# A change to a kernel

A Trainium2 kernel in raw Bass. Each change is traced through the code before it is run; then its result is given, and at the end why.

## The inputs

The reference program's inputs, by name, type and shape:

~~~text
L0_attn_x: float32 [1, 2048, 128]
L0_attn_adaptive_scale: float32 [16]
L0_attn_Wq: float32 [1024, 128]
L0_attn_bq: float32 [1024]
L0_attn_Wk: float32 [1024, 128]
L0_attn_bk: float32 [1024]
L0_attn_Wv: float32 [1024, 128]
L0_attn_bv: float32 [1024]
L0_attn_Wo: float32 [128, 1024]
L0_attn_bo: float32 [128]
L0_attn_gamma: float32 [128]
L0_attn_beta: float32 [128]
L0_ffn_in_proj_w: float32 [384, 128]
L0_ffn_in_proj_b: float32 [384]
L0_ffn_out_w: float32 [128, 128]
L0_ffn_out_b: float32 [128]
L0_ffn_gate_w: float32 [8, 128]
L0_ffn_gate_b: float32 [8]
L0_ffn_w1: float32 [8, 512, 128]
L0_ffn_b1: float32 [8, 512]
L0_ffn_w2: float32 [8, 128, 512]
L0_ffn_b2: float32 [8, 128]
L0_ffn_ln1_g: float32 [128]
L0_ffn_ln1_b: float32 [128]
L0_ffn_ln2_g: float32 [128]
L0_ffn_ln2_b: float32 [128]
L1_attn_Wq: float32 [128, 128]
L1_attn_bq: float32 [128]
L1_attn_Wk: float32 [128, 128]
L1_attn_bk: float32 [128]
L1_attn_Wv: float32 [128, 128]
L1_attn_bv: float32 [128]
L1_ffn_w_router: float32 [128, 8]
L1_ffn_w1: float32 [8, 128, 256]
L1_ffn_w3: float32 [8, 128, 256]
L1_ffn_w2: float32 [8, 256, 128]
L1_ffn_sw1: float32 [128, 256]
L1_ffn_sw3: float32 [128, 256]
L1_ffn_sw2: float32 [256, 128]
~~~

## The kernel

This version passes the check below. Parts that the changes do not touch are left out, as marked.

~~~python
from contextlib import ExitStack
import concourse.bass as bass
from concourse import mybir
F32 = mybir.dt.float32
F32R = mybir.dt.float32r
BF16 = mybir.dt.bfloat16
F16 = mybir.dt.float16
ALU = mybir.AluOpType
ACT = mybir.ActivationFunctionType
AX_X = mybir.AxisListType.X
P = 128
N = 2048
D = 128
NT = N // P
BLK = 512
NB = N // BLK
TPB = BLK // P
H = 16
HD = 64
VW = 2 * HD + 1
# ... lines 21 to 36 left out
class Count:
    def __init__(self, i, times, plus):
        self.i, self.times, self.plus = i, times, plus
    def __add__(self, c):
        return Count(self.i, self.times, self.plus + c)
    def __sub__(self, c):
        return self + -c
    def __mul__(self, c):
        return Count(self.i, self.times * c, self.plus * c)
    def value(self):
        return self.i * self.times + self.plus
BASES = {}
def ge(eng, sem, value):
    if isinstance(value, Count):
        if not isinstance(value.i, int):
            key = (id(value.i), sem.name, value.times)
            if key not in BASES:
                register = eng.alloc_register(f"{sem.name}_base")
                eng.reg_mov(register, value.i * value.times)
                BASES[key] = eng.snap(register, donate=True)
            value = BASES[key] + value.plus
        else:
            value = value.value()
    if not (isinstance(value, int) and value <= 0):
        eng.wait_ge(sem, value)
def spread(ap, n):
    return ap.rearrange("p (o w) -> p o w", o=1).broadcast_to([P, n, ap.shape[1]])
def each(ap, w):
    return ap.rearrange("p (n o) -> p n o", o=1).broadcast_to([P, ap.shape[1], w])
class Norm:
    def __init__(self, ctx, nc, name):
        self.bn = ctx.enter_context(nc.semaphore(f"{name}_bn"))
        self.mv = ctx.enter_context(nc.semaphore(f"{name}_mv"))
# ... lines 70 to 72 left out
        sb = lambda what, w: ctx.enter_context(nc.sbuf_tensor(f"{name}_{what}", [P, w], F32))
        self.st = sb("stats", NT * 6)
        self.mean_var = sb("mean_var", NT * 2)
        self.ve, self.root, self.rstd, self.t = (sb(w, NT) for w in ("ve", "root", "rstd", "t"))
    def mean(self, t):
        return self.mean_var[:, 2 * t:2 * t + 1]
    def vector(self, dve, src, ready=None):
        for t in range(NT):
            if ready:
                ready(t)
            dve.bn_stats(self.st[:, 6 * t:6 * t + 6], src[:, t * D:(t + 1) * D]).then_inc(self.bn, 1)
# ... lines 84 to 90 left out
        dve.reciprocal(self.rstd[:, :], self.root[:, :]).then_inc(self.r, 1)
# ... lines 92 to 100 left out
    def scalar(self, act):
        act.wait_ge(self.var, 1)
        act.activation(self.root[:, :], self.ve[:, :], ACT.Sqrt).then_inc(self.sd, 1)
    def apply(self, dve, dst, src, t, done):
        dve.tensor_scalar(dst[:, t * D:(t + 1) * D], src[:, t * D:(t + 1) * D], self.mean(t),
                          self.rstd[:, t:t + 1], ALU.subtract, ALU.mult).then_inc(done, 1)
class Router:
    def __init__(self, ctx, nc, name):
        self.sem = ctx.enter_context(nc.semaphore(f"{name}_route"))
        self.ex = ctx.enter_context(nc.semaphore(f"{name}_route_exp"))
        sb = lambda what, w: ctx.enter_context(nc.sbuf_tensor(f"{name}_{what}", [P, w], F32))
        self.lg, self.pr, self.eq, self.one, self.rest, self.two, self.w = (
            sb(x, NT * E0) for x in ("logits", "probs", "eq", "first", "rest", "second", "combine"))
        self.m = sb("top", NT)
        self.order = ctx.enter_context(nc.sbuf_tensor(f"{name}_order", [P, NT * E0], F32))
# ... lines 116 to 122 left out
    def vector(self, dve, logits_psum, bias):
        v, m = self.v, self.m
        for e in range(E0):
            self.step(dve, dve.memset(v(self.order)[:, :, e], float(E0 - e)))
        if bias is None:
            self.step(dve, dve.tensor_copy(self.lg[:, :], logits_psum))
        else:
            self.step(dve, dve.tensor_tensor(v(self.lg), logits_psum.rearrange("p (t e) -> p t e", e=E0),
                                             spread(bias, NT), ALU.add))
        self.step(dve, dve.tensor_reduce(m[:, :], v(self.lg), AX_X, ALU.max))
        self.step(dve, dve.tensor_tensor(v(self.lg), v(self.lg), each(m[:, :], E0), ALU.subtract))
# ... lines 134 to 138 left out
        self.step(dve, dve.tensor_tensor(self.rest[:, :], self.pr[:, :], self.one[:, :], ALU.subtract))
        self.step(dve, dve.tensor_tensor(self.rest[:, :], self.rest[:, :], self.one[:, :], ALU.subtract))
        self.pick(dve, self.rest, self.two)
        self.step(dve, dve.tensor_tensor(self.one[:, :], self.one[:, :], self.two[:, :], ALU.add))
# ... lines 143 to 146 left out
        assert self.n == self.STEPS
# ... lines 148 to 157 left out
    LOGITS = E0 + 3
    STEPS = LOGITS + 3 + 5 + 2 + 5 + 5
def load_and_normalise(nc, K):
    ps, ident, xnT = K.ps, K.ident, K.xnT
    with ExitStack() as ctx:
        x = ctx.enter_context(nc.sbuf_tensor("x_in", [P, N], F32))
        xn = ctx.enter_context(nc.sbuf_tensor("xn_tok", [P, N], F32))
        norm = Norm(ctx, nc, "n_in")
        sem = lambda n: ctx.enter_context(nc.semaphore(n))
        x_loaded = [sem(f"x_loaded{b}") for b in range(NB)]
        zeroed, xn_ready, xn_turned, xnT_ready = sem("ident_zeroed"), sem("xn_ready"), sem("xn_turned"), sem("xnT_ready")
        block = ctx.enter_context(nc.Block())
        @block.sync
        def _(sp):
            for b in range(NB):
                sp.dma_start(x[:, b * BLK:(b + 1) * BLK].rearrange("p (t d) -> p t d", d=D),
                             K.x[b * BLK:(b + 1) * BLK, :].rearrange("(t p) d -> p t d", p=P)).then_inc(x_loaded[b], 16)
            sp.dma_start(K.cols[:, :], K.cols_dram).then_inc(K.consts_loaded, 16)
            sp.dma_start(K.rows[:, :], K.rows_dram.broadcast_to([P, NROW])).then_inc(K.consts_loaded, 16)
        @block.gpsimd
        def _(pool):
            pool.memset(ident[:, :], 0.0).then_inc(zeroed, 1)
            pool.wait_ge(zeroed, 1)
            pool.affine_select(out=ident[:, :], in_=ident[:, :], compare_op=ALU.not_equal, fill=1.0,
                               base=0, pattern=[[-1, P]], channel_multiplier=1).then_inc(K.ident_ready, 1)
# ... lines 183 to 195 left out
        def _(act):
            norm.scalar(act)
            for b in range(NB):
                act.wait_ge(xn_turned, TPB * (b + 1))
                act.activation(xnT[:, b * BLK:(b + 1) * BLK], ps[:, b, :], ACT.Copy).then_inc(xnT_ready, 1)
def blk(t, b):
    return t[:, b * BLK:(b + 1) * BLK]
def gate_of_first_block(nc, K):
    ps, ident, xnT = K.ps, K.ident, K.xnT
    with ExitStack() as ctx:
        sb = lambda n, w: ctx.enter_context(nc.sbuf_tensor(n, [P, w], F32))
        sem = lambda n: ctx.enter_context(nc.semaphore(n))
        wv, wo, gw = sb("f0_wv", D), sb("f0_wo", D), sb("f0_gate_w", E0)
        b2 = ctx.enter_context(nc.sbuf_tensor("f0_b2", [E0, D], F32))
        cT = ctx.enter_context(nc.sbuf_tensor("f0_combineT", [E0, N], F32))
# ... lines 211 to 215 left out
        hr = sb("f0_hidden", 8 * BLK)
        hs = sb("f0_hidden_weighted", 8 * BLK)
        norm1, norm2, router = Norm(ctx, nc, "f0_n1"), Norm(ctx, nc, "f0_n2"), Router(ctx, nc, "f0")
        loaded = sem("f0_loaded")
        w_loaded = [sem(f"f0_w_loaded{h}") for h in range(2)]
# ... lines 221 to 227 left out
        UE = NB * FT0
        block = ctx.enter_context(nc.Block())
        @block.sync
        def _(sp):
# ... lines 232 to 235 left out
            def weights(e, half):
                sp.dma_start(w1[half][:, :], K.f0_w1[e]).then_inc(w_loaded[half], 16)
                sp.dma_start(w2[half][:, :], K.f0_w2[e]).then_inc(w_loaded[half], 16)
                sp.dma_start(b1[half][:, :], K.f0_b1[e]).then_inc(w_loaded[half], 16)
            def weighting(e, half):
                sp.dma_start(cb[half][:, :], K.combine_dram[e].broadcast_to([P, N])).then_inc(w_loaded[half], 16)
# ... lines 242 to 254 left out
        def _(pe):
            pe.wait_ge(loaded, 64)
            for b in range(NB):
                pe.matmul(ps[:, b, :], wv[:, :], blk(xnT, b), start=True, stop=True).then_inc(v_mm, 1)
# ... lines 259 to 261 left out
            def turn(src, t, base, done):
                pe.transpose(ps[:, base + t // TPB, (t % TPB) * P:(t % TPB + 1) * P], src[:, t * P:(t + 1) * P],
                             ident[:, :]).then_inc(done, 1)
# ... lines 265 to 274 left out
            pe.wait_ge(router.sem, Router.STEPS)
# ... lines 276 to 286 left out
            def pair(i, first=False):
                base = i * (2 * UE)
                for half in range(2):
                    pe.wait_ge(w_loaded[half], i * 64 + 64)
                    for b in range(NB):
                        u0 = half * UE + b * FT0
                        for ft in range(FT0):
                            ge(pe, h_relu, base + (u0 + ft - FT0 + 1))
                            pe.matmul(ps[:, ft, :], w1[half][:, ft * P:(ft + 1) * P], blk(x1T, b),
                                      start=True, stop=True).then_inc(h_mm, 1)
                        if not (first and u0 == 0):
                            for ft in range(FT0):
                                out_product(base + (u0 - FT0 + ft), half if b else 1 - half, (b - 1) % NB, ft)
# ... lines 300 to 308 left out
        def _(act):
            def copy_out(dst, done, ready, base, w=P):
                for b in range(NB):
                    act.wait_ge(ready, TPB * (b + 1))
                    act.activation(blk(dst, b), ps[0:w, base + b, :], ACT.Copy).then_inc(done, 1)
            act.wait_ge(K.consts_loaded, 32)
            for b in range(NB):
                act.wait_ge(v_mm, b + 1)
                act.activation(blk(vT, b), ps[:, b, :], ACT.Identity, bias=K.col(C_VB)).then_inc(v_ready, 1)
# ... lines 318 to 322 left out
            def pair(i):
                base = i * (2 * UE)
                for half in range(2):
                    for b in range(NB):
                        for ft in range(FT0):
                            u = half * UE + b * FT0 + ft
                            act.wait_ge(h_mm, base + (u + 1))
                            ge(act, h_weighted, base + (u - 7))
                            act.activation(blk(hr, u % 8), ps[:, ft, :], ACT.Relu,
                                           bias=b1[half][:, ft:ft + 1]).then_inc(h_relu, 1)
# ... lines 333 to 341 left out
        def _(dve):
            dve.wait_ge(K.consts_loaded, 32)
            for b in range(NB):
                dve.wait_ge(o_mm, b + 1)
                dve.scalar_tensor_tensor(out=blk(r1T, b), in0=ps[:, NB + b, :], scalar=K.col(C_OUTB),
                                         in1=blk(xnT, b), op0=ALU.add, op1=ALU.add).then_inc(r1T_ready, 1)
            affine_norm(dve, K, norm1, r1, x1, r1_ready, x1_step, x1_ready, "ln1_g", "ln1_b")
            dve.wait_ge(logits_mm, 1)
            router.vector(dve, ps[:, 0, 0:NT * E0], K.row("gate_b"))
            def pair(i):
                base = i * (2 * UE)
                for half in range(2):
                    dve.wait_ge(w_loaded[half], i * 64 + 64)
                    for b in range(NB):
                        for ft in range(FT0):
                            u = half * UE + b * FT0 + ft
                            dve.wait_ge(h_relu, base + (u + 1))
                            ge(dve, y_mm, base + (u - 7))
# ... lines 360 to 368 left out
def affine_norm(dve, K, norm, src, dst, src_ready, step, done, g, b, count=0):
    norm.vector(dve, src, lambda t: dve.wait_ge(src_ready, t // TPB + 1))
    n = count
    for k in range(NB):
        for t in range(k * TPB, (k + 1) * TPB):
            norm.apply(dve, dst, src, t, step)
        n += TPB
        tiles = blk(dst, k).rearrange("p (t d) -> p t d", d=D)
        dve.wait_ge(step, n)
        dve.tensor_tensor(tiles, tiles, spread(K.row(g), TPB), ALU.mult).then_inc(step, 1)
        n += 1
        dve.wait_ge(step, n)
        dve.tensor_tensor(tiles, tiles, spread(K.row(b), TPB), ALU.add).then_inc(done, 1)
class Kit:
    def col(self, c):
        return self.cols[:, c:c + 1]
    def row(self, name):
        at, w = ROWS[name]
        return self.rows[:, at:at + w]
STEPS = NB * NT
LAG = 3
SB = 3
PBUF = 5
O_BANK = 3
M_BANK = 5
W_BANK = 7
# ... lines 395 to 408 stand in the diff
def lower_on_vector(mt):
    return mt in ON_VECTOR
def lower_count(k, on_vector):
    full, part = divmod(k, NT)
    n = sum(lower_on_vector(m) == on_vector for m in range(part))
    return full * (NV if on_vector else NT - NV) + n
def attention_of_first_block(nc, K):
    ps, ident, xnT, yT = K.ps, K.ident, K.xnT, K.yT
    bank = lambda b: ps[:, b, :]
    values = K.values[:, :].rearrange("p (t h w) -> p t h w", t=NT, h=H)
    with ExitStack() as ctx:
        sb = lambda n, w: ctx.enter_context(nc.sbuf_tensor(n, [P, w], F32))
        sem = lambda n: ctx.enter_context(nc.semaphore(n))
        wv, bv, v32 = sb("a0_wv", H * HD), sb("a0_bv", H * HD), sb("a0_v32", 4 * BLK)
# ... lines 423 to 427 left out
        def _(sp):
            sp.dma_start(wv[:, :], K.a0_wv).then_inc(loaded, 16)
            sp.dma_start(bv[:, :], K.a0_bv.broadcast_to([P, H * HD])).then_inc(loaded, 16)
        @block.tensor
        def _(pe):
            pe.wait_ge(loaded, 32)
            for u in range(UNITS):
                t, half = divmod(u, 2)
                ge(pe, v_sum, u - 7)
                pe.matmul(bank(u % 8), xnT[:, t * P:(t + 1) * P], blk(wv, half), start=True, stop=True).then_inc(v_mm, 1)
        def part(u, first):
            t, half = divmod(u, 2)
            return values[:, t, half * 8:half * 8 + 8, first:first + HD]
        def source(u):
            return blk(v32, u % 4).rearrange("p (h d) -> p h d", d=HD)
        @block.vector
        def _(dve):
            dve.memset(values[:, :, :, HD], 1.0).then_inc(ones, 1)
            dve.tensor_scalar(yT[:, :], xnT[:, :], K.col(C_BO), None, ALU.add).then_inc(ones, 1)
            dve.wait_ge(loaded, 32)
            for u in range(UNITS):
                dve.wait_ge(v_mm, u + 1)
                ge(dve, v_low, u - 3)
                dve.tensor_tensor(blk(v32, u % 4), bank(u % 8), blk(bv, u % 2), ALU.add).then_inc(v_sum, 1)
                if u:
                    dve.wait_ge(v_high, u)
                    dve.tensor_tensor(part(u - 1, HD + 1), source(u - 1), part(u - 1, 0), ALU.subtract).then_inc(v_low, 1)
            dve.wait_ge(v_high, UNITS)
            dve.tensor_tensor(part(UNITS - 1, HD + 1), source(UNITS - 1), part(UNITS - 1, 0), ALU.subtract).then_inc(v_low, 1)
# ... lines 457 to 459 left out
                act.wait_ge(v_sum, u + 1)
                act.activation(part(u, 0), source(u), ACT.Copy).then_inc(v_high, 1)
    with ExitStack() as ctx:
        sb = lambda n, w, dt=F32, p=P: ctx.enter_context(nc.sbuf_tensor(n, [p, w], dt))
        sem = lambda n: ctx.enter_context(nc.semaphore(n))
        two = lambda n, w, dt=F32: [sb(f"{n}{s}", w, dt) for s in range(2)]
# ... lines 466 to 476 stand in the diff
        o_low, o_sum, o_rz = sb("o_low", TPB * HD), sb("o_sum", TPB * HD), sb("o_rz", TPB)
        ctxt = sb("contexts", NT * P)
        ctxT = sb("contextsT", BLK)
        prob_high = prob[:, :].bitcast(BF16).rearrange("p (n two) -> p n two", two=2)[:, :, 1]
        O = ps[:, O_BANK:O_BANK + 2, 0:2 * VW].rearrange("p b (j w) -> p b j w", w=VW)
# ... lines 482 to 490 stand in the diff
            sem(n) for n in ("scored", "exp_done", "low_pool", "low_vector", "pv_done"))
        o_low_copied, o_free, o_summed, ctx_ready = sem("o_low_copied"), sem("o_free"), sem("o_summed"), sem("ctx_ready")
        o_rz_ready = sem("o_rz_ready")
        block = ctx.enter_context(nc.Block())
        class Half:
            def __init__(self, i, s, main=True, prep=True):
                self.i, self.s, self.main, self.prep = i, s, main, prep
                self.pair = Count(i, 1, 0)
                self.h = Count(i, 2, s) if main else Count(0, 0, -1)
                self.g = self.h + 1
                jobs = {}
                if prep:
                    jobs |= PROJ | ROWS_AT
                if main:
                    jobs |= TURN[s]
                if main and isinstance(i, int) and i == 0 and s == 0:
                    jobs = {k: j for k, j in jobs.items() if k not in TURN[0]}
                self.jobs = dict(sorted(jobs.items()))
                before = sorted(self.jobs)
                self.index = {k: n for n, k in enumerate(before)}
                self.weights = Count(i, 1, s) if main else Count(0, 0, 0)
                self.start = isinstance(i, int) and i == 0 and s == 0
                self.end = isinstance(i, int) and i == H // 2 - 1
# ... lines 514 to 522 stand in the diff
            body(Half(0, 1, main=False))
            for s in range(2):
                body(Half(0, s))
            with eng.Fori(1, H // 2 - 1) as i:
                BASES.clear()
                for s in range(2):
                    body(Half(i, s))
            BASES.clear()
            body(Half(H // 2 - 1, 0))
            body(Half(H // 2 - 1, 1, prep=False))
        def lower(eng, x, k, done):
            ge(eng, exp_done, x.h * STEPS + (k + 1))
            ge(eng, pv_done, x.h * STEPS + before(k, PBUF))
            eng.tensor_tensor(blk(prob_low, k % PBUF), blk(prob, k % PBUF), blk(prob_high, k % PBUF),
# ... lines 537 to 557 stand in the diff
                    load_wo(x.pair)
# ... lines 559 to 566 stand in the diff
            def pv(x, k):
                own = k >= 0
                h, s, k = (x.h, x.s, k) if own else (x.h - 1, 1 - x.s, k + STEPS)
                nb, mt = divmod(k, NT)
                if lower_on_vector(mt):
                    ge(pe, low_vector, h * (NB * NV) + lower_count(k + 1, True))
                else:
# ... lines 574 to 578 left out
                at = k % PBUF * BLK
                buf = lambda t, j: t[:, at + j * P:at + (j + 1) * P]
                v = v_head[s][:, mt * VW:(mt + 1) * VW]
                for j in range(TPB):
                    o = O[:, j // 2, j % 2, :]
                    pe.matmul(o, buf(prob_high, j), v, start=(mt == 0 and j % 2 == 0), stop=False, skip_group_check=True)
                    mm = pe.matmul(o[:, 0:HD + 1], buf(prob_low, j), v[:, 0:HD + 1], start=False, stop=(mt == NT - 1),
                                   skip_group_check=True)
                mm.then_inc(pv_done, 1)
            def job(x, k):
# ... lines 589 to 600 stand in the diff
                elif kind == "T":
                    ge(pe, ctx_ready, x.h * NB + (n + 1 if x.s else 0))
                    for j in range(TPB):
                        mm = pe.transpose(ps[:, W_BANK, j * P:(j + 1) * P],
                                          ctxt[:, (n * TPB + j) * P:(n * TPB + j + 1) * P], ident[:, :])
                    mm.then_inc(job_ready, 1)
                else:
                    ge(pe, wo_loaded, x.pair * 16 + 16 * x.s)
                    pe.matmul(bank(W_BANK), wo[:, :], ctxT[:, :], start=True, stop=True).then_inc(job_ready, 1)
            def body(x):
                cur, nxt = x.s, 1 - x.s
                for k in range(STEPS):
# ... lines 613 to 619 stand in the diff
                        m = slice(mt * P, (mt + 1) * P)
                        pe.matmul(bank(k % SB), k_stack[cur][:, m], blk(q_stack[cur], nb), start=True, stop=False)
                        pe.matmul(bank(k % SB), k_low[cur][0:HD + 1, m], blk(q_row[cur], nb)[0:HD + 1, :], start=False,
                                  stop=True).then_inc(scored, 1)
                    if k in x.jobs:
                        job(x, k)
                    if x.prep:
# ... lines 627 to 638 stand in the diff
                    for k in range(STEPS, STEPS + LAG):
                        pv(x, k - LAG)
            ge(pe, k_ones, 2)
            run(pe, body)
            for k in TURN[0]:
                job(tail(), k)
        @block.scalar
        def _(act):
            def low_contexts(h, nb):
                ge(act, pv_done, h * STEPS + (nb + 1) * NT)
                ge(act, o_free, h * NB + nb)
                act.activation(o_low[:, :].rearrange("p (b j w) -> p b j w", b=2, j=2), O[:, :, :, HD + 1:VW],
                               ACT.Copy).then_inc(o_low_copied, 1)
            def job(x, k):
                kind, n = x.jobs[k]
                if kind == "W":
# ... lines 655 to 670 stand in the diff
                                   scale=-1.0).then_inc(job_done, 1)
                else:
                    act.activation(ctxT[:, :], bank(W_BANK), ACT.Copy).then_inc(job_done, 1)
            def body(x):
                for k in range(STEPS):
                    if x.main:
                        ge(act, scored, x.h * STEPS + (k + 1))
                        ge(act, pv_done, x.h * STEPS + before(k, PBUF))
                        act.activation(blk(prob, k % PBUF), bank(k % SB), ACT.Exp).then_inc(exp_done, 1)
                        if k % NT == LAG - 1:
                            if k >= NT:
                                low_contexts(x.h, k // NT - 1)
                            elif not x.start:
                                low_contexts(x.h - 1, NB - 1)
                    if k in x.jobs:
                        job(x, k)
            run(act, body)
            low_contexts(Count(0, 0, H - 1), NB - 1)
            for k in TURN[0]:
# ... lines 690 to 695 stand in the diff
                if x.main:
                    for k in range(STEPS):
                        if not lower_on_vector(k % NT):
                            lower(pool, x, k, low_pool)
            run(pool, body)
        @block.vector
        def _(dve):
            def contexts(h, s, nb):
                ge(dve, o_low_copied, h * NB + (nb + 1))
                rz = o_rz[:, :].rearrange("p (b j) -> p b j", j=2)
                dve.reciprocal(rz, O[:, :, :, HD]).then_inc(o_rz_ready, 1)
                dve.tensor_tensor(o_sum[:, :].rearrange("p (b j w) -> p b j w", b=2, j=2), O[:, :, :, 0:HD],
                                  o_low[:, :].rearrange("p (b j w) -> p b j w", b=2, j=2), ALU.add).then_inc(o_free, 1)
                ge(dve, o_free, h * NB + (nb + 1))
                dst = ctxt[:, :].rearrange("p (t w) -> p t w", w=P)[:, nb * TPB:(nb + 1) * TPB, s * HD:(s + 1) * HD]
                ge(dve, o_rz_ready, h * NB + (nb + 1))
                dve.tensor_tensor(dst, o_sum[:, :].rearrange("p (t w) -> p t w", w=HD), each(o_rz[:, :], HD),
                                  ALU.mult).then_inc(ctx_ready, 1)
# ... lines 714 to 731 stand in the diff
            def body(x):
                nxt = 1 - x.s
# ... lines 734 to 743 stand in the diff
                            contexts(x.h, x.s, k // NT - 1)
                        elif not x.start:
                            contexts(x.h - 1, 1 - x.s, NB - 1)
                    if x.main and lower_on_vector((k - 1) % NT):
                        lower(dve, x, k - 1, low_vector)
                    if k - 1 in x.jobs:
                        job(x, k - 1)
                    if x.prep:
                        for u in max_units(k):
                            ge(dve, max_mm, x.g * MU + (u + 1))
                            dve.reduce_max(maxima[:, u:u + 1], bank(M_BANK + u % 2), AX_X).then_inc(max_taken, 1)
                        if k in TOPS_AT:
                            n = TOPS_AT[k]
                            ge(dve, max_taken, x.g * MU + (n + 1) * MU // 2)
                            dve.tensor_reduce(top[:, n * 8:(n + 1) * 8], maxima[:, n * MU // 2:(n + 1) * MU // 2].rearrange(
                                "p (t b) -> p t b", b=NB), AX_X, ALU.max).then_inc(top_ready, 1)
                        if k == 8:
                            if x.main:
                                ge(dve, pv_done, x.h * STEPS)
                            head = (x.h + 1).value()
                            dve.tensor_copy(v_head[nxt][:, :].rearrange("p (t w) -> p t w", w=VW),
                                            values[:, :, head, :]).then_inc(v_moved, 1)
            run(dve, body)
            contexts(Count(0, 0, H - 1), 1, NB - 1)
            for k in TURN[0]:
                job(tail(), k)
def end_of_first_block(nc, K):
    ps, ident = K.ps, K.ident
    with ExitStack() as ctx:
        sb = lambda n, w: ctx.enter_context(nc.sbuf_tensor(n, [P, w], F32))
        sem = lambda n: ctx.enter_context(nc.semaphore(n))
# ... lines 775 to 785 left out
        def _(pe):
            def turn(src, t, base, done):
                pe.transpose(ps[:, base + t // TPB, (t % TPB) * P:(t % TPB + 1) * P], src[:, t * P:(t + 1) * P],
                             ident[:, :]).then_inc(done, 1)
# ... lines 790 to 819 left out
def second_block(nc, K):
    ps, ident, xT = K.ps, K.ident, K.xn1T
    SCALE = float(D) ** -0.5
# ... lines 823 to 825 left out
    for tile in tiles:
        place[tile] = at
        at += BLK - widths(*tile)
    SW, NTILES = at, len(tiles)
    with ExitStack() as ctx:
        sb = lambda n, w: ctx.enter_context(nc.sbuf_tensor(n, [P, w], F32))
        sem = lambda n: ctx.enter_context(nc.semaphore(n))
        wq, wk, wv, gw = sb("a1_wq", D), sb("a1_wk", D), sb("a1_wv", D), sb("f1_router_w", E0)
        with ExitStack() as inner:
            qT, kT, v = (inner.enter_context(nc.sbuf_tensor(f"a1_{n}", [P, N], F32)) for n in ("qT", "kT", "v"))
            S = inner.enter_context(nc.sbuf_tensor("a1_scores", [P, SW], F32))
            maxima, sums = (inner.enter_context(nc.sbuf_tensor(f"a1_{n}", [P, NTILES], F32)) for n in ("maxima", "sums"))
            small = inner.enter_context(nc.sbuf_tensor("a1_small", [P, 8], F32))
            ones = inner.enter_context(nc.sbuf_tensor("a1_ones", [P, P], F32))
# ... lines 840 to 844 left out
            scores = lambda mt, nb: S[:, place[mt, nb]:place[mt, nb] + BLK - widths(mt, nb)]
# ... lines 846 to 848 left out
            def _(sp):
                for dst, src in ((wq, K.a1_wq), (wk, K.a1_wk), (wv, K.a1_wv), (gw, K.f1_router_w)):
                    sp.dma_start(dst[:, :], src).then_inc(loaded, 16)
            @block.tensor
            def _(pe):
# ... lines 854 to 861 left out
                for n, (mt, nb) in enumerate(tiles):
                    w = widths(mt, nb)
                    ge(pe, s_copied, n - 3)
                    pe.matmul(ps[:, NB + n % 4, w:BLK], kT[:, mt * P:(mt + 1) * P], qT[:, nb * BLK + w:(nb + 1) * BLK],
# ... lines 866 to 873 left out
                for mt in range(NT):
                    for nb in range(mt // TPB, NB):
                        w = widths(mt, nb)
                        pe.wait_ge(e_done, tiles.index((mt, nb)) + 1)
                        mm = pe.matmul(ps[:, nb, w:BLK], v[:, mt * P:(mt + 1) * P], scores(mt, nb), start=(mt == 0),
# ... lines 879 to 884 left out
            def _(pool):
                pool.memset(ones[:, :], 1.0).then_inc(ones_ready, 1)
                for mt, nb in diagonal:
                    pool.wait_ge(s_copied, tiles.index((mt, nb)) + 1)
                    s = scores(mt, nb)[:, 0:P]
                    pool.affine_select(out=s, in_=s, compare_op=ALU.is_ge, fill=-BIG, base=0, pattern=[[1, P]],
                                       channel_multiplier=-1).then_inc(s_masked, 1)
            @block.scalar
            def _(act):
                act.wait_ge(q_mm, 1)
                for n in range(2 * NB):
                    act.wait_ge(q_mm, n + 1)
                    act.activation(blk((qT, kT)[n // NB], n % NB), ps[:, n, :], ACT.Identity,
                                   bias=K.col((C_Q1B, C_K1B)[n // NB])).then_inc(q_ready, 1)
                for n, (mt, nb) in enumerate(tiles):
                    act.wait_ge(s_mm, n + 1)
                    act.activation(scores(mt, nb), ps[:, NB + n % 4, widths(mt, nb):BLK], ACT.Copy).then_inc(s_copied, 1)
                act.wait_ge(m_spread, 1)
                act.activation(small[:, 2:3], ps[:, NB + 1, 0:1], ACT.Copy, scale=-SCALE).then_inc(m_ready, 1)
# ... lines 904 to 906 left out
                for n, (mt, nb) in enumerate(tiles):
                    act.activation(scores(mt, nb), scores(mt, nb), ACT.Exp, bias=small[:, 2:3], scale=SCALE,
                                   accum_out=sums[:, n:n + 1]).then_inc(e_done, 1)
            @block.vector
            def _(dve):
                for b in range(NB):
                    dve.wait_ge(v_mm, TPB * (b + 1))
                    dve.tensor_tensor(blk(v, b).rearrange("p (t d) -> p t d", d=D),
                                      ps[:, b, :].rearrange("p (t d) -> p t d", d=D),
                                      spread(K.row("v1b"), TPB), ALU.add).then_inc(v_ready, 1)
# ... lines 917 to 938 left out
        hg, hu, hs = sb("f1_gate", SLOTS * BLK), sb("f1_product", SLOTS * BLK), sb("f1_hidden", SLOTS * BLK)
        cT = ctx.enter_context(nc.sbuf_tensor("f1_combineT", [E0, N], F32))
        one_row = ctx.enter_context(nc.sbuf_tensor("f1_one", [1, N], F32))
# ... lines 942 to 944 left out
        w_loaded = [sem(f"f1_w_loaded{h}") for h in range(2)]
# ... lines 946 to 950 left out
        UE = NB * FT1
        block = ctx.enter_context(nc.Block())
        @block.sync
        def _(sp):
            def weights(e, s):
                sp.dma_start(w1[s][:, :], K.f1_w1[e]).then_inc(w_loaded[s], 16)
                sp.dma_start(w3[s][:, :], K.f1_w3[e]).then_inc(w_loaded[s], 16)
                sp.dma_start(w2[s][:, :].rearrange("p (k d) -> p k d", d=D),
                             K.f1_w2[e].rearrange("(k p) d -> p k d", p=P)).then_inc(w_loaded[s], 16)
            def weighting(e, s):
                sp.dma_start(cb[s][:, :], K.combine1_dram[e].broadcast_to([P, N])).then_inc(w_loaded[s], 16)
# ... lines 962 to 982 left out
        def experts(eng, body):
# ... lines 984 to 986 left out
            with eng.Fori(1, E0 // 2) as i:
# ... lines 988 to 990 left out
        def _(pe):
# ... lines 992 to 994 left out
            pe.wait_ge(router.sem, Router.STEPS)
# ... lines 996 to 1003 left out
            def body(s, i, u0):
                shared = isinstance(u0, int) and u0 == 0
                second = isinstance(u0, int) and u0 == UE
                pe.wait_ge(w_loaded[s], 64 if shared else (i * 64 + (128 if s else 64)))
# ... lines 1008 to 1061 left out
        def _(pool):
            def body(s, i, u0):
                shared = isinstance(u0, int) and u0 == 0
                pool.wait_ge(w_loaded[s], 64 if shared else (i * 64 + (128 if s else 64)))
                for b in range(NB):
                    for ft in range(FT1):
                        k = b * FT1 + ft
                        pool.wait_ge(h_mult, u0 + (k + 1))
                        ge(pool, y_mm, u0 + (k - SLOTS + 1))
                        pool.tensor_tensor(blk(hs, k), blk(hu, k), blk(cb[s], b), ALU.mult).then_inc(h_ready, 1)
            experts(pool, body)
def two_blocks_kernel(nc, t, out, stop_after=99):
    with ExitStack() as ctx:
# ... lines 1075 to 1081 stand in the diff
        sb = lambda n, w, dt=F32: ctx.enter_context(nc.sbuf_tensor(n, [P, w], dt))
        K.ps = ctx.enter_context(nc.psum_tensor("ps", [P, 8, BLK], F32))
        K.ident, K.cols, K.rows = sb("ident", P), sb("cols", NCOL), sb("rows", NROW)
        K.g0 = sb("g0", N)
        K.ident_ready = ctx.enter_context(nc.semaphore("ident_ready"))
        K.consts_loaded = ctx.enter_context(nc.semaphore("consts_loaded"))
        with ExitStack() as first:
            K.yT = first.enter_context(nc.sbuf_tensor("yT", [P, N], F32))
            with ExitStack() as a:
                K.xnT = a.enter_context(nc.sbuf_tensor("xnT", [P, N], F32))
                load_and_normalise(nc, K)
                gate_of_first_block(nc, K)
                K.values = a.enter_context(nc.sbuf_tensor("values", [P, NT * H * VW], F16))
                attention_of_first_block(nc, K)
            K.x1, K.xn1T = (first.enter_context(nc.sbuf_tensor(n, [P, N], F32)) for n in ("x1", "xn1T"))
            K.sT = K.yT
# ... lines 1098 to 1112 stand in the diff
                                          "L0_attn_gamma", "L0_attn_beta", "L1_attn_bv", "L0_ffn_gate_b")])
    t = {
        "x": i["L0_attn_x"].reshape(N, D), "cols": cols, "rows": rows[None],
        "f0_wv": i["L0_ffn_in_proj_w"][2 * D:].T, "f0_wo": i["L0_ffn_out_w"].T, "f0_gate_w": i["L0_ffn_gate_w"].T,
        "f0_b2": i["L0_ffn_b2"], "f0_w1": i["L0_ffn_w1"].transpose(0, 2, 1),
# ... lines 1118 to 1124 stand in the diff
        "f1_w3": np.concatenate([i["L1_ffn_sw3"][None], i["L1_ffn_w3"]]),
        "f1_w2": np.concatenate([i["L1_ffn_sw2"][None], i["L1_ffn_w2"]]),
    }
    return {n: np.ascontiguousarray(a) for n, a in t.items()}
def kernel(**inputs):
    import concourse.bacc as _bacc
    from concourse.bass_utils import run_bass_kernel_spmd as _run
    nc = _bacc.Bacc("TRN2", target_bir_lowering=False, num_devices=1)
    arrays = {f"in_{n}": a for n, a in layout(inputs).items()}
    aps = {n: nc.dram_tensor(f"in_{n}", arrays[f"in_{n}"].shape, F32, kind="ExternalInput").ap() for n in NAMES}
    out = nc.dram_tensor("out", (N, D), F32, kind="ExternalOutput").ap()
    two_blocks_kernel(nc, aps, out)
    r = _run(nc, [arrays], core_ids=[0])
    return r.results[0]["out"].reshape(1, N, D)
~~~

## The check

Each version is built for the chip and then run in the instruction-level simulator with its race detector on. The run must end, and the outputs must be finite and agree with the reference within bounds. A version can fail by a data race, a semaphore race, a deadlock, NaN or inf, wrong values, a read of memory that it has not written, or a refusal by the build. The simulator fills memory that was never written with NaN and refuses most reads of bytes that still belong to an earlier tile.

## Change 1, to the kernel above

~~~diff
--- before.py
+++ after.py
@@ -395,14 +395,15 @@
 MU = NT * NB
 ON_VECTOR = (1, 4, 7, 10, 13)
 NV = len(ON_VECTOR)
-PROJ = {0: ("K", 0), 1: ("K", 1), 2: ("K", 2), 3: ("K", 3), 4: ("Q", 0), 5: ("Q", 1), 7: ("Q", 2), 9: ("Q", 3)}
+PROJ = {0: ("P", 0), 1: ("P", 1), 2: ("P", 2), 3: ("P", 3)}
 ROWS_AT = {43: ("N", 0), 63: ("N", 1)}
 TOPS_AT = {41: 0, 62: 1}
 TURN = ({6: ("T", 3), 8: ("W", 3)},
-        {22: ("T", 0), 24: ("W", 0), 39: ("T", 1), 41: ("W", 1), 54: ("T", 2), 56: ("W", 2)})
-MAX_FROM, MAX_TO = 9, 60
+        {21: ("T", 0), 35: ("W", 0), 38: ("T", 1), 51: ("W", 1), 54: ("T", 2), 56: ("W", 2)})
+MAX_FROM, MAX_TO = 10, 62
 def max_units(k):
-    done = lambda j: max(0, min(MU, (j - MAX_FROM) * MU // (MAX_TO - MAX_FROM)))
+    share = [(j >= MAX_FROM) * (2 if j % NT == LAG else 1) for j in range(MAX_TO)]
+    done = lambda j: sum(share[:j]) * MU // sum(share)
     return range(done(k), done(k + 1))
 def before(k, n):
     return k - n + 1 if k >= n else next(j + 1 for j in range(-1, -STEPS, -1) if (j + STEPS) % n == k)
@@ -466,11 +467,12 @@
         q_stack, k_stack = two("q_stack", N, F32R), two("k_stack", N, F32R)
         q_row, k_low = two("q_row", N, F32R), two("k_low", N, F32R)
         v_head = two("v_head", NT * VW, F16)
-        w_qk = two("w_qk", 2 * P)
-        head_cols = two("head_cols", 3)
-        q_cols = two("q_cols", 2)
+        w_kq = two("w_kq", P)
+        head_cols = two("head_cols", 2)
+        kq_cols = two("kq_cols", 2)
+        zeros = ctx.enter_context(nc.sbuf_tensor("zeros", [NT, P], F32))
         wo = sb("a0_wo", D)
-        qk32 = two("qk32_", BLK)
+        kq32 = two("kq32_", BLK)
         maxima, top = sb("maxima", MU), sb("top", NT)
         row = ctx.enter_context(nc.sbuf_tensor("minus_max", [NT // 2, 2 * P], F32R))
         prob, prob_low = sb("prob", PBUF * BLK), sb("prob_low", PBUF * BLK, F16)
@@ -482,9 +484,11 @@
         w_loaded = [sem(f"qk_w_loaded{s}") for s in range(2)]
         wo_loaded, k_ones = sem("wo_loaded"), sem("k_ones")
         row_sent = [sem(f"row_sent{n}") for n in range(2)]
-        cols_step = sem("q_cols_step")
+        cols_step, zeroed = sem("kq_cols_step"), sem("zeroed")
+        row_cleared, q_moved, k_doubled, low_moved, high_moved = (
+            sem(n) for n in ("row_cleared", "q_moved", "k_doubled", "low_moved", "high_moved"))
         job_ready, job_done = sem("job_ready"), sem("job_done")
-        qk_rounded, qk_split = sem("qk_rounded"), sem("qk_split")
+        rounded, split = sem("kq_rounded"), sem("kq_split")
         max_mm, max_taken, top_ready = sem("max_mm"), sem("max_taken"), sem("top_ready")
         v_moved = sem("v_moved")
         scored, exp_done, low_pool, low_vector, pv_done = (
@@ -514,9 +518,9 @@
                 if not main:
                     self.job0 = Count(0, 0, 0)
                 elif isinstance(i, int) and i == 0:
-                    self.job0 = Count(0, 0, 10 if s == 0 else 20)
+                    self.job0 = Count(0, 0, 6 if s == 0 else 12)
                 else:
-                    self.job0 = Count(i, 28, 8 if s == 0 else 20)
+                    self.job0 = Count(i, 20, 4 if s == 0 else 12)
             def job(self, k):
                 return self.job0 + self.index[k]
         def run(eng, body):
@@ -537,21 +541,39 @@
                               ALU.subtract).then_inc(done, 1)
         def tail():
             x = Half(H // 2, 0, prep=False)
-            x.job0 = Count(0, 0, (H // 2 - 1) * 28 + 26)
+            x.job0 = Count(0, 0, (H // 2 - 1) * 20 + 18)
             return x
         @block.sync
         def _(sp):
             def load(h, s):
-                sp.dma_start(w_qk[s][:, :], K.a0_wqk[h.value()]).then_inc(w_loaded[s], 16)
+                sp.dma_start(w_kq[s][:, :], K.a0_wkq[h.value()]).then_inc(w_loaded[s], 16)
                 sp.dma_start(head_cols[s][:, :], K.a0_cols[h.value()]).then_inc(w_loaded[s], 16)
             def load_wo(i):
                 sp.dma_start(wo[:, :], K.a0_wo[i.value()]).then_inc(wo_loaded, 16)
+            def move(dst, src, done):
+                f32 = lambda a: a.bitcast(F32) if a.dtype == F32R else a
+                sp.dma_start(f32(dst), f32(src)).then_inc(done, 16)
             load(Count(0, 0, 0), 0)
             load(Count(0, 0, 1), 1)
             load_wo(Count(0, 0, 0))
             def body(x):
+                nxt = 1 - x.s
+                if x.prep:
+                    if x.main:
+                        ge(sp, scored, x.h * STEPS)
+                    ge(sp, zeroed, 1)
+                    move(q_row[nxt][HD:HD + 1, :], zeros[:, :], row_cleared)
+                    for n in range(NB):
+                        ge(sp, rounded, x.g * NB + (n + 1))
+                        move(blk(q_row[nxt], n)[0:HD, :], blk(k_stack[nxt], n)[HD:P, :], q_moved)
+                    ge(sp, q_moved, x.g * (16 * NB) + 16 * NB)
+                    move(k_stack[nxt][HD:P, :], k_stack[nxt][0:HD, :], k_doubled)
+                    ge(sp, split, x.g * NB + NB)
+                    move(k_low[nxt][0:HD, :], q_stack[nxt][0:HD, :], low_moved)
+                    ge(sp, low_moved, x.g * 16 + 16)
+                    move(q_stack[nxt][0:HD, :], q_row[nxt][0:HD, :], high_moved)
                 if x.main and not x.end:
-                    ge(sp, qk_split, x.h * 8 + 8)
+                    ge(sp, split, x.h * NB + NB)
                     load(x.h + 2, x.s)
                 if x.main and x.s == 0 and not x.start:
                     ge(sp, job_ready, x.job(8) + 1)
@@ -559,8 +581,7 @@
                 if x.prep:
                     for k, (_, n) in ROWS_AT.items():
                         ge(sp, job_done, x.job(k) + 1)
-                        sp.dma_start(q_row[1 - x.s][HD:HD + 1, n * 2 * BLK:(n + 1) * 2 * BLK].bitcast(F32),
-                                     row[:, n * P:(n + 1) * P].bitcast(F32)).then_inc(row_sent[n], 16)
+                        move(q_row[nxt][HD:HD + 1, n * 2 * BLK:(n + 1) * 2 * BLK], row[:, n * P:(n + 1) * P], row_sent[n])
             run(sp, body)
         @block.tensor
         def _(pe):
@@ -589,12 +610,10 @@
                 kind, n = x.jobs[k]
                 ge(pe, job_done, x.job(k))
                 nxt = 1 - x.s
-                if kind in "KQ":
-                    if (kind, n) == ("K", 0):
+                if kind == "P":
+                    if n == 0:
                         ge(pe, w_loaded[nxt], x.weights * 32 + 32)
-                    c = 0 if kind == "Q" else P
-                    pe.matmul(bank(W_BANK), w_qk[nxt][:, c:c + P], blk(xnT, n), start=True,
-                              stop=True).then_inc(job_ready, 1)
+                    pe.matmul(bank(W_BANK), w_kq[nxt][:, :], blk(xnT, n), start=True, stop=True).then_inc(job_ready, 1)
                 elif kind == "N":
                     ge(pe, top_ready, x.g * 2 + (n + 1))
                     pe.transpose(ps[0:NT // 2, W_BANK, 0:P], top[:, n * 8:(n + 1) * 8], ident[:, :]).then_inc(job_ready, 1)
@@ -613,7 +632,8 @@
                     nb, mt = divmod(k, NT)
                     if x.main:
                         if k == 0:
-                            ge(pe, qk_split, x.h * 8 + 8)
+                            ge(pe, low_moved, x.h * 16 + 16)
+                            ge(pe, high_moved, x.h * 16 + 16)
                         if k % (2 * NT) == 0:
                             ge(pe, row_sent[nb // 2], x.h * 16 + 16)
                         ge(pe, exp_done, x.h * STEPS + before(k, SB))
@@ -627,12 +647,11 @@
                         for u in max_units(k):
                             nt, mb = divmod(u, NB)
                             if u == 0:
-                                ge(pe, qk_split, x.g * 8 + 5)
-                            elif mb == 0 and nt % TPB == 0:
-                                ge(pe, qk_split, x.g * 8 + (5 + nt // TPB))
+                                ge(pe, row_cleared, x.g * 16 + 16)
+                                ge(pe, k_doubled, x.g * 16 + 16)
                             ge(pe, max_taken, x.g * MU + (u - 1))
-                            pe.matmul(bank(M_BANK + u % 2), q_stack[nxt][:, nt * P:(nt + 1) * P], blk(k_stack[nxt], mb),
-                                      start=True, stop=True).then_inc(max_mm, 1)
+                            pe.matmul(bank(M_BANK + u % 2), q_row[nxt][0:HD + 1, nt * P:(nt + 1) * P],
+                                      blk(k_stack[nxt], mb)[0:HD + 1, :], start=True, stop=True).then_inc(max_mm, 1)
                     if x.main and not (k < LAG and x.start):
                         pv(x, k - LAG)
                 if x.main and not x.prep:
@@ -655,16 +674,11 @@
                     return
                 ge(act, job_ready, x.job(k) + 1)
                 nxt = 1 - x.s
-                if kind == "K":
-                    ge(act, qk_split, x.g * 8 + (n - 1))
-                    act.activation(qk32[n % 2][:, :], bank(W_BANK), ACT.Identity, bias=head_cols[nxt][:, 1:2]).then_inc(job_done, 1)
-                elif kind == "Q":
+                if kind == "P":
                     ge(act, cols_step, x.g * 2 + 2)
-                    ge(act, qk_split, x.g * 8 + (NB + n - 1))
-                    act.activation(qk32[n % 2][:, :], bank(W_BANK), ACT.Identity, bias=q_cols[nxt][:, 1:2],
-                                   scale=q_cols[nxt][:, 0:1])
-                    act.activation(blk(q_row[nxt], n)[0:HD, :], ps[0:HD, W_BANK, :], ACT.Identity,
-                                   bias=q_cols[nxt][0:HD, 1:2], scale=q_cols[nxt][0:HD, 0:1]).then_inc(job_done, 1)
+                    ge(act, split, x.g * NB + (n - 1))
+                    act.activation(kq32[n % 2][:, :], bank(W_BANK), ACT.Identity, bias=kq_cols[nxt][:, 1:2],
+                                   scale=kq_cols[nxt][:, 0:1]).then_inc(job_done, 1)
                 elif kind == "N":
                     ge(act, row_sent[n], x.g * 16)
                     act.activation(row[:, n * P:(n + 1) * P], ps[0:NT // 2, W_BANK, 0:P], ACT.Copy,
@@ -690,6 +704,7 @@
                 job(tail(), k)
         @block.gpsimd
         def _(pool):
+            pool.memset(zeros[:, :], 0.0).then_inc(zeroed, 1)
             for s in range(2):
                 pool.memset(k_low[s][HD:HD + 1, :].bitcast(F32), 1.0).then_inc(k_ones, 1)
             def body(x):
@@ -714,18 +729,12 @@
             def job(x, k):
                 kind, n = x.jobs[k]
                 nxt = 1 - x.s
-                if kind in "KQ":
-                    m = n + (NB if kind == "Q" else 0)
+                if kind == "P":
                     ge(dve, job_done, x.job(k) + 1)
-                    stack = blk((k_stack if kind == "K" else q_stack)[nxt], n)
-                    dve.tensor_copy(stack, qk32[n % 2][:, :]).then_inc(qk_rounded, 1)
-                    ge(dve, qk_rounded, x.g * 8 + (m + 1))
-                    if kind == "K":
-                        dst, rows = blk(k_low[nxt], n)[0:HD, :], slice(0, HD)
-                    else:
-                        dst, rows = stack[HD:P, :], slice(HD, P)
-                    dve.tensor_tensor(dst, qk32[n % 2][rows, :], stack.bitcast(F32)[rows, :],
-                                      ALU.subtract).then_inc(qk_split, 1)
+                    high = blk(k_stack[nxt], n)
+                    dve.tensor_copy(high, kq32[n % 2][:, :]).then_inc(rounded, 1)
+                    ge(dve, rounded, x.g * NB + (n + 1))
+                    dve.tensor_tensor(blk(q_stack[nxt], n), kq32[n % 2][:, :], high.bitcast(F32), ALU.subtract).then_inc(split, 1)
                 elif kind == "W":
                     ge(dve, job_ready, x.job(k) + 1)
                     dve.tensor_tensor(blk(yT, n), blk(yT, n), bank(W_BANK), ALU.add).then_inc(job_done, 1)
@@ -734,10 +743,10 @@
                 for k in range(STEPS):
                     if x.prep and k == 0:
                         ge(dve, w_loaded[nxt], x.weights * 32 + 32)
-                        dve.tensor_scalar(q_cols[nxt][:, 0:1], head_cols[nxt][:, 2:3], float(HD) ** -0.5, None,
+                        dve.tensor_scalar(kq_cols[nxt][:, 0:1], head_cols[nxt][:, 1:2], float(HD) ** -0.5, None,
                                           ALU.mult).then_inc(cols_step, 1)
                         ge(dve, cols_step, x.g * 2 + 1)
-                        dve.tensor_tensor(q_cols[nxt][:, 1:2], head_cols[nxt][:, 0:1], q_cols[nxt][:, 0:1],
+                        dve.tensor_tensor(kq_cols[nxt][:, 1:2], head_cols[nxt][:, 0:1], kq_cols[nxt][:, 0:1],
                                           ALU.mult).then_inc(cols_step, 1)
                     if x.main and k % NT == LAG:
                         if k >= NT:
@@ -1075,7 +1084,7 @@
         K = Kit()
         K.out = out
         (K.x, K.cols_dram, K.rows_dram, K.f0_wv, K.f0_wo, K.f0_gate_w, K.f0_b2, K.f0_w1, K.f0_w2, K.f0_b1,
-         K.a0_wv, K.a0_bv, K.a0_wqk, K.a0_cols, K.a0_wo, K.a1_wq, K.a1_wk, K.a1_wv, K.f1_router_w, K.f1_w1,
+         K.a0_wv, K.a0_bv, K.a0_wkq, K.a0_cols, K.a0_wo, K.a1_wq, K.a1_wk, K.a1_wv, K.f1_router_w, K.f1_w1,
          K.f1_w3, K.f1_w2) = (t[n] for n in NAMES)
         K.combine_dram = nc.dram_tensor("combine0", [E0, 1, N], F32, kind="Internal").ap()
         K.combine1_dram = nc.dram_tensor("combine1", [E1, 1, N], F32, kind="Internal").ap()
@@ -1098,15 +1107,15 @@
             end_of_first_block(nc, K)
             second_block(nc, K)
 NAMES = ("x", "cols", "rows", "f0_wv", "f0_wo", "f0_gate_w", "f0_b2", "f0_w1", "f0_w2", "f0_b1", "a0_wv", "a0_bv",
-         "a0_wqk", "a0_cols", "a0_wo", "a1_wq", "a1_wk", "a1_wv", "f1_router_w", "f1_w1", "f1_w3", "f1_w2")
+         "a0_wkq", "a0_cols", "a0_wo", "a1_wq", "a1_wk", "a1_wv", "f1_router_w", "f1_w1", "f1_w3", "f1_w2")
 def layout(i):
     import numpy as np
     i = {k: np.asarray(v) for k, v in i.items()}
     heads = lambda w: w.reshape(H, HD, D).transpose(0, 2, 1)
-    twice = lambda a: np.concatenate([a, a], axis=2)
-    stacked = lambda b: np.concatenate([b.reshape(H, HD)] * 2, axis=1)
-    head_cols = np.stack([stacked(i["L0_attn_bq"]), stacked(i["L0_attn_bk"]),
-                          np.repeat(i["L0_attn_adaptive_scale"][:, None], P, axis=1)], axis=2)
+    root = np.full((H, HD), float(HD) ** 0.5, np.float32)
+    head_cols = np.stack([np.concatenate([i["L0_attn_bk"].reshape(H, HD), i["L0_attn_bq"].reshape(H, HD)], axis=1),
+                          np.concatenate([root, np.repeat(i["L0_attn_adaptive_scale"][:, None], HD, axis=1)], axis=1)],
+                         axis=2)
     cols = np.concatenate([np.stack([i["L0_attn_bo"], i["L0_ffn_in_proj_b"][2 * D:], i["L0_ffn_out_b"],
                                      i["L1_attn_bq"], i["L1_attn_bk"]]), i["L0_ffn_b1"].reshape(E0 * FT0, P)]).T
     rows = np.concatenate([i[n] for n in ("L0_ffn_ln1_g", "L0_ffn_ln1_b", "L0_ffn_ln2_g", "L0_ffn_ln2_b",
@@ -1118,7 +1127,7 @@
         "f0_w2": i["L0_ffn_w2"].transpose(0, 2, 1).reshape(E0, FT0, P, D).transpose(0, 2, 1, 3).reshape(E0, P, FT0 * D),
         "f0_b1": i["L0_ffn_b1"].reshape(E0, FT0, P).transpose(0, 2, 1),
         "a0_wv": i["L0_attn_Wv"].T, "a0_bv": i["L0_attn_bv"][None],
-        "a0_wqk": np.concatenate([twice(heads(i["L0_attn_Wq"])), twice(heads(i["L0_attn_Wk"]))], axis=2),
+        "a0_wkq": np.concatenate([heads(i["L0_attn_Wk"]), heads(i["L0_attn_Wq"])], axis=2),
         "a0_cols": head_cols, "a0_wo": i["L0_attn_Wo"].T.reshape(H // 2, P, D),
         "a1_wq": i["L1_attn_Wq"], "a1_wk": i["L1_attn_Wk"], "a1_wv": i["L1_attn_Wv"], "f1_router_w": i["L1_ffn_w_router"],
         "f1_w1": np.concatenate([i["L1_ffn_sw1"][None], i["L1_ffn_w1"]]),
~~~

### Trace

1. Hunks in order.
 - Constants: PROJ shrinks to four "P" jobs at k=0..3; TURN[1] and `max_units` are re-timed.
 - Buffers: `w_kq`, `kq_cols`, `kq32` replace the older names; `zeros` [16,128] is new.
 - Semaphores: `zeroed`, `row_cleared`, `q_moved`, `k_doubled`, `low_moved`, `high_moved`, `rounded`, `split`.
 - `job0` and `tail` get new numbers.
 - SP: five kinds of SBUF-to-SBUF move over `q_row`, `k_stack`, `k_low`, `q_stack`.
 - PE: one projection per block into bank 7; score waits on `low_moved`/`high_moved`; max matmuls read 65 rows of `q_row` and `k_stack`.
 - ACT: one scaled write to `kq32`. Pool: memset of `zeros`.
 - DVE: `high` into `k_stack`, low part into `q_stack`; `kq_cols`.
 - Host layout: `a0_wkq`, two-column `a0_cols`.

2. Job counts. The prologue runs 4 P + 2 N = 6 jobs, so half (0,0) starts at 6. It drops TURN[0] and runs 6, so half (0,1) starts at 12. That one runs 6+6=12, ending at 24. For i=1, s=0: 20+4=24; it runs 8, giving 32 = 20+12. Half (7,1) starts at 152 and runs 6, ending at 158 = 7*20+18, the tail. All agree.

3. Schedule of the max units. `share` sums to 52 + 3 (k=19, 35, 51) = 55. Unit 0 falls at k=10, since done(11)=64//55=1. At k=41, done(42)=34*64//55=39, so DVE has taken at least 32 units before its wait for `TOPS_AT[41]`. At k=62, done(63)=64. N jobs at 43 and 63 follow their tops. No self-wait by DVE arises.

4. TURN. Contexts 0, 1, 2 are produced by DVE at k=19, 35, 51; T sits at 21, 38, 54. W at 35 reads `ctxT` from T at 21, with no T between. `job_done` serialises bank 7. These close.

5. Arithmetic. Rows 0..63 of `kq_cols[:,0]` are 8/8=1, rows 64..127 the adaptive scale over 8; the bias is multiplied alike. `k_stack` first holds [Kh;Qh], `q_stack` [Kl;Ql]. The moves end with `q_row`=Qh, `k_stack`=[Kh;Kh], `k_low`=Kl, `q_stack`=[Qh;Ql]. Scores give Kh·Qh + Kh·Ql + Kl·Qh − max. The values are right if the moves are ordered.

6. Is row 64 right in the max matmul? `q_row` row 64 is zero after `row_cleared`, and `k_stack` row 64 is written (Kh row 0 after `k_doubled`). PE waits for both at u==0. The true max row for columns 0..1023 is sent after job 43, which needs `top_ready`, hence units 0..31 taken; those are exactly the units reading these columns. Units 32 and up read columns 1024 onward. Closed.

7. New operands. The zero move is [16,128] to [1,2048], 2048 elements each, through F32 bitcasts on SP, so no DMA cast. `zeros` is written by Pool and SP waits `ge(sp, zeroed, 1)`. The DVE subtract's two inputs and output start at partition 0, so the quadrants match. Buffers shrink: two `w_qk` tiles lose 512 bytes each per partition, against 512 for `zeros`.

8. Reuse across halves. Before any move SP waits `ge(sp, scored, x.h * STEPS)`, so scoring of head h-1 has finished with the `nxt` buffers. DVE writes `k_stack[nxt]` and `q_stack[nxt]` after `job_done`, which follows the P matmul, issued after that scoring on PE; the Trainium skill's TensorE page says matmuls complete in program order. Old DMA readers of these buffers were waited on by PE through `k_doubled`, `low_moved`, `high_moved`. Closed.

9. Within one half, are the moves ordered against DVE? Prologue, g=0, nxt=0, block n=3. DVE: `dve.tensor_copy(high, kq32[n % 2][:, :]).then_inc(rounded, 1)` brings `rounded` to 4. DVE then waits for 4 and issues `dve.tensor_tensor(blk(q_stack[nxt], n), kq32[n % 2][:, :], high.bitcast(F32), ALU.subtract).then_inc(split, 1)`. This reads all 128 rows of `k_stack[0]`, columns 1536..2047, and brings `split` to 4.
 SP at `rounded`>=4 issues the fourth `q_moved` transfer, waits `q_moved`>=64, and then issues `move(k_stack[nxt][HD:P, :], k_stack[nxt][0:HD, :], k_doubled)`. That writes rows 64..127 of columns 0..2047, inside what the subtract reads.

10. Does anything order that subtract before the write? The wait `ge(sp, split, x.g * NB + NB)` stands after the `k_doubled` move, so it cannot. `rounded`=4 comes from the copy, before the subtract starts. `q_moved`=64 descends only from `rounded` and DMA completion. For n=0..2, their subtracts precede the n=3 copy on DVE's strict FIFO, and the n=3 P activation waits `split`>=2, which covers n=0 and n=1. Block 2's order rests on the queue alone; block 3 has neither. Earlier SP waits (`scored`, `zeroed`) precede all of this. SP's own `load` wait on `split` also comes later.
 The DMA's fixed cost of about 2 µs would usually let the subtract finish, so the values may come out right, but elapsed time is not an order.

11. Remaining moves. `low_moved` reads `q_stack` after `split`=4, and `high_moved` overwrites its upper rows after `low_moved` completes; `high_moved` reads `q_row` after `q_moved`=64. Four transfers share `q_moved`, but only the full 64 is waited on. PE waits `low_moved` and `high_moved` before scoring. These close.

12. Weighing. No deadlock, count error or wrong formula was found. The fault is in step 10: DVE's read of `k_stack[nxt]` rows 64..127 in block 3 and the `k_doubled` DMA write have no semaphore between them, on every half from the prologue on. The forecast is that the race detector reports this read against write.

Verdict before the run: it fails with a data race (chance of passing: 10 in 100).

### Result

The version failed with a data race.

~~~text
RaceCondition: Single-core race (core 0)
WRITE(k_stack0) without proper synchronization with prior op READ(k_stack0) which is DVE instruction #421, but this WRITE is only synchronized with DVE instructions through #420. The current op is SDMA packets on HWDGE queue of SP (qSPDynamicHW) engines 0,1,2,3,4,5,6,7,8,9,10,11,12,13,14,15 (#55 on engine 0).
Prior Instruction I-11953 : DVE TensorTensor wait:S[kq_rounded]>=4 out=[dt.float32r@q_stack0_set+1536:[[2048, 128], [1, 512]]] in=[dt.float32@kq32_1_set:[[512, 128], [1, 512]], dt.float32@k_stack0_set+1536:[[2048, 128], [1, 512]]] op=AluOpType.subtract  update:S[kq_split]++1
Current Instruction I-2034 :  SP DMACopy wait:S[q_moved]>=64 out=[dt.float32@k_stack0_set+131072:[[2048, 64], [1, 2048]]] in=[dt.float32@k_stack0_set:[[2048, 64], [1, 2048]]] queue=qSPDynamicHW mode=Copy oob_is_err=True cce_op=AluOpType.bypass single_packet=False ant_dge_precooked=False  update:S[k_doubled]+=16
~~~

## Trying a fix

Steps 9 and 10 found this fault. The prior READ is block 3's subtract, I-11953, waiting `kq_rounded`>=4; the WRITE is I-2034, waiting only `q_moved`>=64. The doubling move needs `split` at NB first, and moving SP's existing wait above it supplies that in every half.

~~~diff
--- before.py
+++ after.py
@@ -568,6 +568,6 @@
                         move(blk(q_row[nxt], n)[0:HD, :], blk(k_stack[nxt], n)[HD:P, :], q_moved)
                     ge(sp, q_moved, x.g * (16 * NB) + 16 * NB)
+                    ge(sp, split, x.g * NB + NB)
                     move(k_stack[nxt][HD:P, :], k_stack[nxt][0:HD, :], k_doubled)
-                    ge(sp, split, x.g * NB + NB)
                     move(k_low[nxt][0:HD, :], q_stack[nxt][0:HD, :], low_moved)
                     ge(sp, low_moved, x.g * 16 + 16)
~~~

With `split` at `x.g * NB + NB`, all four subtracts have finished reading `k_stack[nxt]` before the doubling write is issued. The subtracts depend on the P jobs and `rounded`, never on `k_doubled`, so no cycle arises, and no count or buffer changes. `low_moved` still follows the same wait. The remaining risk is a second race in the other moves or the re-timed jobs, hidden by this early stop, or a value error; the printed waits appear to close them. Chance of passing: 87 in 100.

The patched version passed the check.

The patched version passed, so the reordered wait cures the fault; it was not run on a chip. No hidden second fault appeared. The cause says the wait supplies the order "in every half", but the body with `prep=False` makes no such move. The doubling move, and the max matmuls behind `k_doubled`, give up their possible overlap with block 3's subtract. No other place needed mending.

## Why change 1 failed

An overwrite must be ordered after the last read of the old bytes; the rule comes from the message. `q_moved` descends from the copy, and `split` marks the end of the read. Before the change no DMA wrote `k_stack`: the copy and the subtract both ran on DVE.

A chip has the same gap: the Trainium skill's overview calls unsynced concurrent access a real hazard. A late subtract would take Kh for Qh and spoil Ql.

The trace in hindsight. The forecast was right, by the real cause. Steps 9 and 10 decided it, and they hold but for one phrase in step 9: the write is not "inside what the subtract reads" but overlaps it, in rows 64..127 of columns 1536..2047.

Step 12 is false in "on every half from the prologue on": `body(Half(H // 2 - 1, 1, prep=False))` makes no move, so 16 of the 17 bodies have the race.

The recounted numbers hold: jobs 6, 12, 24, 32, 158; shares 52 + 3 = 55; done(42) = 39.

The first result fits the trace's view that the queue covers blocks 0 to 2, since DVE is ordered through #420, likely the fourth copy. The trace named no second fault, and the patched version showed none.

To carry over. When an instruction or a DMA overwrites part of a buffer, check that it is ordered after every read of the old bytes, on each engine or queue that reads them, and not only after the instruction that wrote them: here `rounded` marked the copy and `split` the later read.
